# A change to a kernel

A Trainium2 kernel in raw Bass for eight cores. Each change is traced through the code before it is run; then its result is given, and at the end why.

## The inputs

The reference program's inputs, by name, type and shape, before any split over the cores:

~~~text
L0_attn_hidden_states: float32 [1, 2048, 128]
L0_attn_Wq: float32 [128, 128]
L0_attn_bq: float32 [128]
L0_attn_Wk: float32 [128, 128]
L0_attn_bk: float32 [128]
L0_attn_Wv: float32 [128, 128]
L0_attn_bv: float32 [128]
L0_attn_Wo: float32 [128, 128]
L0_attn_bo: float32 [128]
L0_attn_rel_W: float32 [3, 256]
L0_attn_rel_b: float32 [3]
L0_attn_logical_bias: float32 [16, 3]
L0_attn_gate_W: float32 [16, 128]
L0_attn_gate_b: float32 [16]
L0_ffn_Wr1: float32 [128, 64]
L0_ffn_br1: float32 [64]
L0_ffn_ln_scale: float32 [64]
L0_ffn_ln_bias: float32 [64]
L0_ffn_Wr2: float32 [64, 8]
L0_ffn_br2: float32 [8]
L0_ffn_W1: float32 [8, 128, 1024]
L0_ffn_b1: float32 [8, 1024]
L0_ffn_W2: float32 [8, 512, 128]
L0_ffn_b2: float32 [8, 128]
~~~

## The kernel

This version passes the check below. Parts that the changes do not touch are left out, as marked.

~~~python
from contextlib import ExitStack
from dataclasses import dataclass
import concourse.bass as bass
from concourse import mybir
F32 = mybir.dt.float32
F16 = mybir.dt.float16
I32 = mybir.dt.int32
ALU = mybir.AluOpType
ACT = mybir.ActivationFunctionType
AX_X = mybir.AxisListType.X
P = 128
NCORES = 8
S, D = 2048, 128
H, HD = 16, 8
# ... lines 15 to 17 left out
NS = 512
FC = S // NS
CT = NS // P
GROUPS, SIDES, GH = 4, 2, 2
SIDE = P // SIDES
PIECE = GH * HD
LOW_QUERIES, SHIFT_ROW, LOW_KEYS = PIECE, 2 * PIECE, 3 * PIECE
SHIFT_ROWS = 2 * GH
SHIFT_UNIT = 32.0
UQ = P // GH
UNITS = OWN // UQ
# ... lines 29 to 35 left out
HALVES = 2
# ... lines 37 to 39 left out
VG, VH = 4, 2
VP = H // VH
VW = VH * HD + 1
# ... lines 43 to 50 left out
FIRST = [("ident", P), ("wkC", D), ("bkC", 1), ("wqS", GROUPS * P),
         ("bqS", GROUPS), ("qmask", 1), ("zmask", GH), ("relI", 3), ("relJ", 3), ("gateT", 2 * H), ("relb", 3),
         ("gateb", H), ("gateb2", HPS), ("bias", 3 * BH)]
LATER = [("wvT", D), ("woT", GH * D), ("bv", VP * HD), ("bo", D), ("diag", IB), ("wr1", R1), ("br1", R1), ("lns", R1), ("lnb", R1),
         ("wr2", E), ("br2", E), ("b2", D), ("before", E * E), ("b1", E * 2 * FT)]
AT, n = {}, 0
for _name, _w in FIRST + LATER:
    AT[_name] = slice(n, n + _w)
# ... lines 59 to 62 left out
def build(nc, x, consts, w1, w2, out):
# ... lines 64 to 66 left out
    with ctx:
        def sb(name, shape, dt, c=ctx):
            return c.enter_context(nc.sbuf_tensor(name, shape, dt))
        def sem(name, c=ctx):
            return c.enter_context(nc.semaphore(name))
        psS = ctx.enter_context(nc.psum_tensor("psS", [P, 2, 2 * NS], F32))
        psO = ctx.enter_context(nc.psum_tensor("psO", [P, NS], F32))
        psM = ctx.enter_context(nc.psum_tensor("psM", [P, 2, NS], F32))
        psX = ctx.enter_context(nc.psum_tensor("psX", [P, NS], F32))
        banks = [psS[:, 0, 0:NS], psS[:, 0, NS:], psS[:, 1, 0:NS], psS[:, 1, NS:],
                 psO[:, :], psM[:, 0, :], psM[:, 1, :], psX[:, :]]
# ... lines 78 to 108 left out
def variance_and_bits(nc, dve, done, eps, g, t):
    variance_with_eps(nc, done, eps, g, slice(t, t + 1))
# ... lines 111 to 137 left out
def layer(nc, sb, sem, g):
    C, xs, banks, cst = g["C"], g["xs"], g["banks"], g["cst"]
    psS, psO, psM, psX = g["psS"], g["psO"], g["psM"], g["psX"]
    stats, mv, rstd, offset = g["stats"], g["mv"], g["rstd"], g["offset"]
    p_dram, a_dram, w1, w2, out = g["p_dram"], g["a_dram"], g["w1"], g["w2"], g["out"]
    with ExitStack() as ctx:
# ... lines 144 to 147 left out
        V = sb("V", [P, T, H // VH, VW], F32, ctx)
# ... lines 149 to 151 left out
        zm = sb("zm", [P, GH], F16, ctx)
        qum = sb("qum", [P, GROUPS, OWN], F16, ctx)
        qud = sb("qud", [P, GROUPS, OWN], F16, ctx)
        qb = sb("qb", [P, UNITS, GROUPS, GH, UQ], F16, ctx)
# ... lines 156 to 182 left out
        osb = sb("osb", [P, VH * P], F32, ctx)
        den = sb("den", [P, VH, VG], F32, ctx)
        att = sb("att", [P, VP, HD], F32, ctx)
        attT = sb("attT", [VP * HD, GH, P], F32, ctx)
# ... lines 187 to 209 left out
        names = ["first", "later", "bn", "rs", "xn", "xn_act", "tr", "xt", "kc", "kh", "kl", "units", "w_small", "w_q",
# ... lines 211 to 213 left out
                 "exps", "av", "osb", "o_ps", "den", "att", "attb", "aT_ps", "aT", "y_ps", "bo", "y", "st",
# ... lines 215 to 220 left out
        for half in range(HALVES):
            s[f"k_in{half}"] = sem(f"a_k_in{half}", ctx)
            for w in range(P // UQ):
                for v in range(SIDES):
                    s[f"st_in{half}{w}{v}"] = sem(f"a_st_in{half}{w}{v}", ctx)
                    if half:
                        s[f"st_late{half}{w}{v}"] = sem(f"a_st_late{half}{w}{v}", ctx)
        for w in range(P // UQ):
# ... lines 229 to 233 left out
        UB = UQ // IB // SIDES
        ST_INS = 16 * 2
        W2_PIECES = 4
        QSCALE = float(HD) ** -0.5
# ... lines 238 to 249 left out
        def cols(c):
            return slice(c * NS, (c + 1) * NS)
        def unit(n):
            return divmod(n, P // UQ)
        def relation_sums(t, c):
            half, at = divmod(c, FC // HALVES)
            return prob[:, t, half, :, at * NS:(at + 1) * NS]
# ... lines 257 to 260 left out
        WHOLE = slice(0, CW)
        QUARTERS = (slice(0, NS), slice(NS, CW))
        def place(t, c, cols=None):
            return 2 * (0 if (t, c) == (0, 0) else 3 + c if t == 1 else 1 + QUARTERS.index(cols))
        max_banks = (psM[:, 0, :], psM[:, 1, :], psX[:, :])
# ... lines 266 to 269 left out
        with nc.Block() as block:
            @block.sync
            def _(sp):
# ... lines 273 to 276 left out
                def stack_keys(half):
                    sp.wait_ge(s["kl"], 2 * (half + 1))
                    here = slice(half * CW, (half + 1) * CW)
                    for first, part in ((0, kh), (LOW_QUERIES, kh), (LOW_KEYS, kl)):
                        for v in range(SIDES):
                            sp.dma_start(kst[v * SIDE + first:v * SIDE + first + PIECE, :, here],
                                         part[v * SIDE:(v + 1) * SIDE, here]).then_inc(s[f"k_in{half}"], 16)
# ... lines 284 to 287 left out
                def write_parts(t, c, w, cols=WHOLE):
                    k, mine = half_of(t, c), slice(w * UQ, (w + 1) * UQ)
                    sp.dma_start(p_dram[k, mine, :, cols], pp[mine, k % 2, :, cols]).then_inc(s[f"p_out{w}"], 16)
                def read_stack(t, c, w, written, cols=WHOLE, landed="st_in"):
                    k, mine = half_of(t, c), slice(w * UQ, (w + 1) * UQ)
                    whole = p_dram[k, mine, :, cols].rearrange("(b v i) a n -> v (i a) b n", v=SIDES, i=IB)
                    high = p_dram[k, mine, 0:4:2, cols].rearrange("(b v i) r n -> v (i r) b n", v=SIDES, i=IB)
                    blocks = slice(w * UB, (w + 1) * UB)
# ... lines 296 to 320 left out
                def load_w1(e):
# ... lines 322 to 330 left out
                    for half in range(2):
                        here = slice(half * F, (half + 1) * F)
                        sp.dma_start(w1raw[e % 2][:, here], w1[e, :, here]).then_inc(s[f"w1_in{e % 2}{half}"], 16)
                    sp.wait_ge(s[f"w1_in{e % 2}0"], 16 * (e // 2 + 1))
                def load_w2(i):
# ... lines 336 to 339 left out
                    some = slice(i * E // W2_PIECES, (i + 1) * E // W2_PIECES)
# ... lines 341 to 346 left out
                for half in range(HALVES):
                    sp.wait_ge(s[f"k_in{half}"], K_INS)
# ... lines 349 to 397 left out
            def _(pool):
# ... lines 399 to 404 left out
                nc.gpsimd.tensor_tensor(wnat[:, 0:2], C("relI")[:, 0:2], C("relI")[:, 2:3].to_broadcast([P, 2]),
                                        ALU.subtract).then_inc(s["w_nat"], 1)
                nc.gpsimd.tensor_copy(wnat[:, 2:], C("gateT")).then_inc(s["w_nat"], 1)
                nc.gpsimd.tensor_tensor(drb[:, :], C("relb")[:, 0:2], C("relb")[:, 2:3].to_broadcast([P, 2]),
                                        ALU.subtract).then_inc(s["w_nat"], 1)
                J = C("relJ")
                nc.gpsimd.tensor_tensor(dJ[:, 0:2], J[:, 0:2], J[:, 2:3].to_broadcast([P, 2]), ALU.subtract).then_inc(s["w_small"], 1)
                nc.gpsimd.tensor_tensor(dJ[:, 2:3], J[:, 1:2], J[:, 0:1], ALU.subtract).then_inc(s["w_small"], 1)
                L = C("bias").rearrange("p (r h) -> p r h", h=BH)
                nc.gpsimd.tensor_tensor(dL[:, 0:2, :], L[:, 0:2, :], L[:, 2:3, :].to_broadcast([P, 2, BH]),
# ... lines 415 to 425 left out
                nc.gpsimd.memset(V[:, :, :, VW - 1:VW], 1.0).then_inc(s["v_ones"], 1)
# ... lines 427 to 429 left out
                def diagonal(n):
                    t, w = unit(n)
                    blocks = slice(n * UB, (n + 1) * UB)
                    rows = slice(w * UB * H, (w + 1) * UB * H)
                    nc.gpsimd.tensor_tensor(
                        acur[:, t, rows, :],
                        ast[:, blocks, :].rearrange("p b (h a) -> p (b h) a", a=1).to_broadcast([P, UB * H, IB]),
                        diag[:, :].rearrange("p (a i) -> p a i", a=1).to_broadcast([P, UB * H, IB]),
# ... lines 438 to 457 left out
                def queries(n):
                    full = [P, GROUPS, GH, UQ]
                    mine = qud[:, :, n * UQ:(n + 1) * UQ]
                    nc.gpsimd.tensor_tensor(qb[:, n], mine.rearrange("p g (a i) -> p g a i", a=1).to_broadcast(full),
                                            zm[:, :].rearrange("p (a z b) -> p a z b", a=1, b=1).to_broadcast(full),
# ... lines 463 to 467 left out
                for r in range(2):
                    nc.gpsimd.tensor_tensor(gated[:, :, r, :], gate, dL[:, r:r + 1, 0:H].to_broadcast([P, QT, H]),
                                            ALU.mult).then_inc(s["gate"], 1)
                nc.gpsimd.tensor_tensor(gtop[:, :, :], gate2, dL[:, 2:3, H:].to_broadcast([P, UNITS, HPS]),
                                        ALU.mult).then_inc(s["gate"], 1)
                pool.wait_ge(s["gate"], 3)
                for t in range(QT):
                    twice = gated[:, t, :, :].rearrange("p r (a h) -> p r a h", a=1).to_broadcast([P, 2, 2, H])
                    nc.gpsimd.tensor_copy(gparts[:, 0, t], twice).then_inc(s["gparts"], 1)
                for t in range(QT):
                    twice = gated[:, t, :, :].rearrange("p r (a h) -> p r a h", a=1).to_broadcast([P, 2, 2, H])
# ... lines 479 to 500 left out
                nc.gpsimd.tensor_tensor(xs[:, 0:QT, :], xs[:, 0:QT, :],
                                        C("bo").rearrange("p (a d) -> p a d", a=1).to_broadcast([P, QT, D]),
# ... lines 503 to 506 left out
                def split_w1(e):
                    raw = w1raw[e % 2]
                    for half in range(2):
                        pool.wait_ge(s[f"w1_in{e % 2}{half}"], 16 * (e // 2 + 1))
# ... lines 511 to 527 left out
            def _(act):
                act.dma_start(cst[:, 0:N_FIRST], g["consts"][:, 0:N_FIRST]).then_inc(s["first"], 16)
                act.preload_act_table_set("natural_log_exp_and_others")
                def root(c):
                    rough_root(nc, act, s["rs"], g, slice(CT * c, CT * (c + 1)), ROOT_STEPS * c)
                def normalize(c):
                    act.wait_ge(s["rs"], ROOT_STEPS * (c + 1))
                    for t in range(CT * c + ON_DVE, CT * (c + 1)):
                        nc.scalar.activation(xn[:, t, :], xs[:, t, :], ACT.Identity, bias=offset[:, t:t + 1],
                                             scale=rstd[:, t:t + 1]).then_inc(s["xn_act"], 1)
# ... lines 538 to 574 left out
                def values(c):
                    act.wait_ge(s["v_ps"], c + 1)
                    nc.scalar.copy(V[:, CT * c:CT * (c + 1), :, 0:VW - 1],
                                   banks[VALUES[c % 2]].rearrange("p (t g n) -> p t g n", t=CT, g=H // VH)).then_inc(s["v"], 1)
                root(0)
                normalize(0)
                root(1)
                tokens(0)
                normalize(1)
# ... lines 584 to 586 left out
                normalize(2)
                root(3)
                normalize(3)
# ... lines 590 to 611 left out
                def top_columns(n):
# ... lines 613 to 615 left out
                    for z in range(GH):
                        half = slice(z * UQ, (z + 1) * UQ)
                        nc.scalar.activation(
                            shpad[half, :, :].rearrange("p g (v r) -> p g v r", v=SIDES)[:, :, :, SHIFT_ROW + GH + z],
                            gtop[half, n, :].rearrange("p (g v) -> p g v", v=SIDES), ACT.Copy,
                            scale=-1.0).then_inc(s["sh_top"], 1)
                def shift_rows(n):
# ... lines 623 to 625 left out
                    nc.scalar.activation(qb[row:row + SHIFT_ROWS, n].rearrange("p g z i -> p (g z i)"),
                                         psX[row:row + SHIFT_ROWS, :], ACT.Copy,
# ... lines 628 to 638 left out
                def copy_outputs(n):
# ... lines 640 to 642 left out
                    nc.scalar.copy(osb[:, :], psO[:, 0:VH * P]).then_inc(s["osb"], 1)
                def copy_transposed(n):
# ... lines 645 to 648 left out
                    nc.scalar.copy(attT[:, :, w * UQ:(w + 1) * UQ],
                                   psX[0:VP * HD, 2 * P:3 * P].rearrange("p (z i) -> p z i", z=GH)).then_inc(s["aT"], 1)
                def copy_tokens(t):
# ... lines 652 to 655 left out
                def column_root(roots):
                    rough_root(nc, act, s[roots], g, slice(0, 1))
# ... lines 658 to 685 left out
                beside.update({ROUTE_AT["copy_tokens"]: (copy_tokens, 0), ROUTE_AT["router_gelu"]: (router_gelu, 0),
                               ROUTE_AT["copy_hidden"]: (copy_hidden, 0), ROUTE_AT["sigmoid"]: (sigmoid, 0),
                               ROUTE_AT["token_statistics"] + 1: (column_root, "rs0"),
                               ROUTE_AT["router_statistics"] + 1: (column_root, "hrs0")})
                for k in range(STEPS):
# ... lines 691 to 694 left out
                    if n > 0 and j == OUT_TRANSPOSE_AT - 1:
# ... lines 696 to 705 left out
                beside = {LAST_AT["copy_transposed"]: copy_transposed, LAST_AT["copy_tokens"]: copy_tokens,
# ... lines 707 to 713 left out
            def _(dve):
                def statistics(c):
# ... lines 716 to 725 left out
                    return slice(CT * c, CT * (c + 1))
                def normalize(c):
                    tiles = slice(CT * c, CT * (c + 1))
                    dve.wait_ge(s["rs"], ROOT_STEPS * c + 6)
                    nc.vector.scalar_tensor_tensor(offset[:, tiles], mv[:, tiles, 0], -1.0, rstd[:, tiles], ALU.mult,
                                                   ALU.mult).then_inc(s["rs"], 1)
                    for t in range(CT * c, CT * c + ON_DVE):
                        nc.vector.tensor_scalar(xn[:, t, :], xs[:, t, :], mv[:, t, 0:1], rstd[:, t:t + 1],
                                                ALU.subtract, ALU.mult).then_inc(s["xn"], 1)
                def root(c):
                    newton_root(nc, dve, s["rs"], g, slice(CT * c, CT * (c + 1)), ROOT_STEPS * c)
# ... lines 737 to 742 left out
                for c in range(FC):
                    if c + 1 < FC:
                        tiles = statistics(c + 1)
                    if c == 3:
                        low_keys(0)
                    root(c)
                    normalize(c)
                    if c + 1 < FC:
                        variance_with_eps(nc, s["rs"], LN_EPS, g, tiles)
                low_keys(1)
                dve.wait_ge(s["w_small"], 4)
                nc.vector.scalar_tensor_tensor(dL[:, 2, :], dL[:, 0, :], 0.0, dL[:, 1, :], ALU.max, ALU.max).then_inc(s["w_top"], 1)
                dve.wait_ge(s["nat_ps"], 1)
                dve.wait_ge(s["w_nat"], 3)
                nat = banks[NATURAL][:, 0:QT * (2 + H)].rearrange("p (t n) -> p t n", t=QT)
                nc.vector.tensor_tensor(alpha[:, :, :], nat[:, :, 0:2],
                                        drb[:, :].rearrange("p (a n) -> p a n", a=1).to_broadcast([P, QT, 2]),
                                        ALU.add).then_inc(s["nat"], 1)
                nc.vector.tensor_tensor(gate, nat[:, :, 2:],
                                        C("gateb").rearrange("p (a n) -> p a n", a=1).to_broadcast([P, QT, H]),
                                        ALU.add).then_inc(s["nat"], 1)
                nat2 = banks[NATURAL][:, P:P + UNITS * HPS].rearrange("p (n h) -> p n h", n=UNITS)
                nc.vector.tensor_tensor(gate2, nat2,
                                        C("gateb2").rearrange("p (a n) -> p a n", a=1).to_broadcast([P, UNITS, HPS]),
                                        ALU.add).then_inc(s["nat"], 1)
                dve.wait_ge(s["nat"], 1)
                nc.vector.tensor_scalar(turn[:, :, 0:2], alpha[:, :, :], -1.0, None, ALU.mult).then_inc(s["turn"], 1)
                nc.vector.tensor_tensor(turn[:, :, 2], alpha[:, :, 1], alpha[:, :, 0], ALU.subtract).then_inc(s["turn"], 1)
                nc.vector.tensor_tensor(turn[:, :, 3], alpha[:, :, 0], alpha[:, :, 1], ALU.subtract).then_inc(s["turn"], 1)
                for gr in range(GROUPS):
                    dve.wait_ge(s["qum"], gr // 2 * 2 + 2)
                    nc.vector.scalar_tensor_tensor(qud[:, gr, :], banks[OWN_QUERIES[gr // 2]][:, gr % 2 * OWN:(gr % 2 + 1) * OWN],
                                                   bqs[:, gr:gr + 1], qum[:, gr, :], ALU.add,
                                                   ALU.subtract).then_inc(s["qud"], 1)
                def sums(c):
                    dve.wait_ge(s["ex"], EXPS * c + 4)
                    a = relation_sums(0, c)
                    nc.vector.tensor_tensor(a, a, ex[:, 0, c % 2, :, :], ALU.add).then_inc(s["add0"], 1)
                    dve.wait_ge(s["add0"], c + 1)
                    nc.vector.tensor_scalar(a, a, CAP, None, ALU.min).then_inc(s["sum0"], 1)
                def cap(c):
                    dve.wait_ge(s["add_last"], c - FC // HALVES + 1)
                    a = relation_sums(0, c)
                    nc.vector.tensor_scalar(a, a, CAP, None, ALU.min).then_inc(s["sum0"], 1)
                def maxima(lo, hi):
                    for m in range(lo, min(hi, MAXS)):
                        dve.wait_ge(s["mxs"], m + 1)
                        nc.vector.reduce_max(mx[:, m:m + 1], psM[:, m % 2, :], AX_X).then_inc(s["mxused"], 1)
                def maximum(job):
                    if job.first:
                        dve.wait_ge(s["sh"], GH * job.unit)
                    dve.wait_ge(s["mxs"], job.done)
                    nc.vector.reduce_max(mx[:, job.m:job.m + 1], max_banks[job.bank], AX_X).then_inc(s["mxused"], 1)
                def shift(n):
                    dve.wait_ge(s["mxused"], MAXS * (n + 1))
                    dve.wait_ge(s["zero_sh"], 1)
                    if n > 0:
                        dve.wait_ge(s["sh_ps"], n)
                    for z in range(GH):
                        half = slice(z * UQ, (z + 1) * UQ)
                        nc.vector.tensor_reduce(
                            shpad[half, :, :].rearrange("p g (v r) -> p g v r", v=SIDES)[:, :, :, SHIFT_ROW + z],
                            mx[half, :].rearrange("p (c g v) -> p g v c", c=FC, v=SIDES), AX_X, ALU.max,
                            negate=True).then_inc(s["sh"], 1)
                def shift_rows(n):
                    dve.wait_ge(s["sh_ps"], n + 1)
                    dve.wait_ge(s["qb"], n + 1)
# ... lines 810 to 831 stand in the diff
                    nc.vector.tensor_tensor(xs[:, t, :], xs[:, t, :], psX[:, 3 * P:], ALU.add).then_inc(s["y"], 1)
                    dve.wait_ge(s["y"], t + 1)
                    nc.vector.bn_stats(stats[:, t, :], xs[:, t, :]).then_inc(s["st"], 1)
                def token_statistics(t):
                    dve.wait_ge(s["st"], t + 1)
                    nc.vector.bn_aggr(mv[:, t, :], stats[:, t, :]).then_inc(s[f"ag{t}"], 1)
                    dve.wait_ge(s[f"ag{t}"], 1)
                    if t == 0:
                        variance_with_eps(nc, s["rs0"], LN_EPS, g, slice(0, 1))
                    else:
                        variance_and_bits(nc, dve, s[f"rs{t}"], LN_EPS, g, t)
                def token_root(t):
                    guess_root(nc, dve, s[f"rs{t}"], g, t)
                def normalize_tokens(t):
                    dve.wait_ge(s[f"rs{t}"], ROOTED_STEPS[t])
                    nc.vector.tensor_scalar(xn2[:, t, :], xs[:, t, :], mv[:, t, 0:1], rstd[:, t:t + 1],
                                            ALU.subtract, ALU.mult).then_inc(s["xn2"], 1)
                def low_tokens(t):
                    dve.wait_ge(s["x_hi"], t + 1)
                    nc.vector.tensor_tensor(xp[:, 1, t, :], xT2[:, t, :], xp[:, 0, t, :], ALU.subtract).then_inc(s["x_lo"], 1)
                def router_statistics(t):
                    dve.wait_ge(s["h_ps"], t + 1)
                    done = s[f"h{t}"]
                    nc.vector.tensor_tensor(hr[:, t, :], banks[ROUTE[t]][:, P:P + R1], C("br1"), ALU.add).then_inc(done, 1)
                    dve.wait_ge(done, 1)
                    nc.vector.bn_stats(stats[:, t, :], hr[:, t, :]).then_inc(done, 1)
                    dve.wait_ge(done, 2)
                    dve.wait_ge(s["xn2"], t + 1)
                    nc.vector.bn_aggr(mv[:, t, :], stats[:, t, :]).then_inc(done, 1)
                def router_variance(t):
                    dve.wait_ge(s[f"h{t}"], 3)
                    if t == 0:
                        variance_with_eps(nc, s["hrs0"], ROUTER_EPS, g, slice(0, 1))
                    else:
                        variance_and_bits(nc, dve, s[f"hrs{t}"], ROUTER_EPS, g, t)
                def router_root(t):
                    guess_root(nc, dve, s[f"hrs{t}"], g, t)
                def normalize_router(t):
                    done, h = s[f"h{t}"], hr[:, t, :]
                    dve.wait_ge(s[f"hrs{t}"], ROOTED_STEPS[t])
                    nc.vector.tensor_scalar(h, h, mv[:, t, 0:1], rstd[:, t:t + 1], ALU.subtract, ALU.mult).then_inc(done, 1)
                    dve.wait_ge(done, 4)
                    nc.vector.tensor_tensor(h, h, C("lns"), ALU.mult).then_inc(done, 1)
                    dve.wait_ge(done, 5)
                    nc.vector.tensor_tensor(h, h, C("lnb"), ALU.add).then_inc(done, 1)
                def before_gelu():
                    done, h = s["h0"], hr[:, 0, :]
                    dve.wait_ge(done, 6)
                    nc.vector.tensor_tensor(hu[:, :], h, h, ALU.mult).then_inc(done, 1)
                    dve.wait_ge(done, 7)
                    nc.vector.tensor_scalar(hu[:, :], hu[:, :], GELU_CUBE, 1.0, ALU.mult, ALU.add).then_inc(done, 1)
                    dve.wait_ge(done, 8)
                    nc.vector.tensor_tensor(hu[:, :], hu[:, :], h, ALU.mult).then_inc(done, 1)
                def after_gelu():
                    done = s["h0"]
                    dve.wait_ge(s["gelu_exp"], 1)
                    nc.vector.tensor_scalar(hu[:, :], hu[:, :], 1.0, CAP, ALU.add, ALU.min).then_inc(done, 1)
                    dve.wait_ge(done, 10)
                    nc.vector.reciprocal(hu[:, :], hu[:, :]).then_inc(done, 1)
                    dve.wait_ge(done, 11)
                    nc.vector.tensor_tensor(hg[:, 0, :], hr[:, 0, :], hu[:, :], ALU.mult).then_inc(s["hg0"], 1)
                def rank(t):
                    done, l = s[f"r{t}"], lgt[:, t, :]
                    dve.wait_ge(s["l_ps"], t + 1)
                    if t > 0:
# ... lines 897 to 899 left out
                    mine = l.rearrange("p (e a) -> p e a", a=1).to_broadcast([P, E, E])
                    other = l.rearrange("p (a e) -> p a e", a=1).to_broadcast([P, E, E])
# ... lines 902 to 907 left out
                    nc.vector.tensor_tensor(flat(same), flat(same), C("before"), ALU.mult).then_inc(done, 1)
# ... lines 909 to 918 left out
                def compare(t):
                    done, l = s[f"r{t}"], lgt[:, t, :]
                    dve.wait_ge(done, 8)
                    nc.vector.reduce_sum(row[:, t:t + 1], apart[:, t, :], AX_X).then_inc(done, 1)
                    dve.wait_ge(done, 9)
                    nc.vector.scalar_tensor_tensor(apart[:, t, :], l, 2.0, row[:, t:t + 1].to_broadcast([P, E]), ALU.mult,
                                                   ALU.subtract).then_inc(done, 1)
                def weigh(t):
                    done, a = s[f"r{t}"], apart[:, t, :]
                    dve.wait_ge(s["sig"], t + 1)
                    if t == 0:
                        nc.vector.tensor_scalar(a, a, 1.0, CAP, ALU.add, ALU.min).then_inc(done, 1)
                        dve.wait_ge(done, 11)
                        nc.vector.reciprocal(a, a).then_inc(done, 1)
                    else:
                        nc.vector.tensor_scalar(a, a, 0.5, 0.5, ALU.mult, ALU.add).then_inc(done, 2)
                    dve.wait_ge(done, 12)
                    nc.vector.tensor_tensor(wts[:, t, :], a, chosen[:, t, :], ALU.mult).then_inc(s[f"w{t}"], 1)
                    dve.wait_ge(s[f"w{t}"], 1)
                    nc.vector.tensor_scalar(down_wts[:, t, :], wts[:, t, :], 1.0 / WSCALE, None, ALU.mult).then_inc(s["wd"], 1)
                def copy_weights(t):
                    dve.wait_ge(s["wT_ps"], t + 1)
                    nc.vector.tensor_copy(wtT[:, t, :], banks[ROUTE[t]][0:E, 0:P]).then_inc(s["wT"], 1)
                def add_b2(t):
                    dve.wait_ge(s["b2_ps"], t + 1)
                    if t > 0:
                        dve.wait_ge(s["acc"], B2_BEFORE)
                    nc.vector.tensor_tensor(xs[:, t, :], xs[:, t, :], banks[ROUTE[t]][:, 2 * P:3 * P], ALU.add).then_inc(s["b2_in"], 1)
                def gated_hidden(n):
                    t, e, ft, to = hidden(n)
                    dve.wait_ge(s["x1ps"], n + 1)
                    dve.wait_ge(s["gl"], n + 1)
                    if ft == 0 and to >= 2:
                        dve.wait_ge(s["yps"], to - 1)
                    nc.vector.scalar_tensor_tensor(hid[:, to % 2, ft, :], banks[X1_BANKS[n % PACE]][:, 0:P],
                                                   b1s[:, e, ft:ft + 1], G[:, n % PACE, :], ALU.add,
                                                   ALU.mult).then_inc(s["hd"], 1)
                def gather(to):
                    t, e = divmod(to, E)
                    dve.wait_ge(s["yps"], to + 1)
                    if e == 0:
                        dve.wait_ge(s["wd"], t + 1)
                    if to in (0, B2_BEFORE):
                        dve.wait_ge(s["b2_in"], t + 1)
                    else:
                        dve.wait_ge(s["acc"], to)
                    nc.vector.scalar_tensor_tensor(xs[:, t, :], banks[SUM_BANK][:, 0:P], down_wts[:, t, e:e + 1], xs[:, t, :],
                                                   ALU.mult, ALU.add).then_inc(s["acc"], 1)
                sums(0)
                low_keys(2)
                maxima(0, 2)
                low_keys(3)
                sums(1)
                maxima(2, CAP_AT[0])
                cap(2)
                maxima(CAP_AT[0], CAP_AT[1])
                cap(3)
                maxima(CAP_AT[1], MAXS)
                shift(0)
                shift_rows(0)
                dve.wait_ge(s["v"], FC)
                nc.vector.memset(psO[:, :], 0.0).then_inc(s["zero_o"], 1)
                for k in range(STEPS):
                    n, j = divmod(k, T)
                    if n + 1 < UNITS and j == SHIFT_AT:
                        shift(n + 1)
                    for job in MAXIMA_AT[k]:
                        maximum(job)
# ... lines 987 to 993 stand in the diff
                        token_statistics(0)
                    if k == ROUTE_AT["token_root"]:
                        improve_column(nc, dve, s["rs0"], g, 0)
                    if k == ROUTE_AT["normalize_tokens"]:
                        normalize_tokens(0)
                    if k == ROUTE_AT["low_tokens"]:
                        low_tokens(0)
                    if k == ROUTE_AT["router_statistics"]:
                        router_statistics(0)
                        router_variance(0)
                    if k == ROUTE_AT["normalize_router"]:
                        improve_column(nc, dve, s["hrs0"], g, 0)
                        normalize_router(0)
                        before_gelu()
                    if k == ROUTE_AT["after_gelu"]:
                        after_gelu()
                    if k == ROUTE_AT["rank"]:
                        rank(0)
                        count(0)
                        choose(0)
                        compare(0)
                    if k == ROUTE_AT["weigh"]:
                        weigh(0)
                copy_weights(0)
                add_b2(0)
                last = QT - 1
                beside = {LAST_AT["residual"]: residual, LAST_AT["token_statistics"]: token_statistics,
                          LAST_AT["token_root"]: token_root, LAST_AT["normalize_tokens"]: normalize_tokens,
                          LAST_AT["low_tokens"]: low_tokens, LAST_AT["router_statistics"]: router_statistics,
                          LAST_AT["router_variance"]: router_variance, LAST_AT["router_root"]: router_root,
                          LAST_AT["normalize_router"]: normalize_router, LAST_AT["rank"]: rank, LAST_AT["count"]: count,
                          LAST_AT["choose"]: choose, LAST_AT["compare"]: compare, LAST_AT["weigh"]: weigh,
                          LAST_AT["copy_weights"]: copy_weights, LAST_AT["add_b2"]: add_b2}
                for n in range(HIDDEN):
                    t, e, ft, to = hidden(n)
                    gated_hidden(n)
                    if n == LAST_AT["normalize"]:
                        normalize(UNITS - 1)
                    if n in beside:
                        beside[n](last)
                    if ft == FT - 2 and to > 0:
                        gather(to - 1)
                gather(QT * E - 1)
            @block.tensor
            def _(pe):
                pe.wait_ge(s["first"], 16)
                def tokens(c):
                    for t in range(CT * c, CT * (c + 1)):
                        i = t - CT * c
                        if i < ON_DVE:
                            pe.wait_ge(s["xn"], ON_DVE * c + i + 1)
                        else:
                            pe.wait_ge(s["xn_act"], (CT - ON_DVE) * c + i - ON_DVE + 1)
                        if c >= 2 and t == CT * c:
                            pe.wait_ge(s["xt"], c - 1)
                        ins = nc.tensor.transpose(banks[TRANSPOSED[c % 2]][:, t % CT * P:(t % CT + 1) * P], xn[:, t, :], C("ident"))
                    ins.then_inc(s["tr"], 1)
                def keys(c):
                    pe.wait_ge(s["xt"], c + 1)
                    nc.tensor.matmul(banks[KEYS[c]], C("wkC"), xT[:, cols(c)], start=True, stop=True).then_inc(s["kc"], 1)
                def natural():
                    pe.wait_ge(s["w_nat"], 3)
                    for t in range(QT):
                        ins = nc.tensor.matmul(banks[NATURAL][:, t * (2 + H):(t + 1) * (2 + H)], xT[:, t * P:(t + 1) * P],
                                               wnat[:, 0:2 + H], start=True, stop=True)
                    for n in range(UNITS):
                        for z in range(GH):
                            ins = nc.tensor.matmul(banks[NATURAL][z * UQ:(z + 1) * UQ, P + n * HPS:P + (n + 1) * HPS],
                                                   xT[:, n * UQ:(n + 1) * UQ],
# ... lines 1063 to 1088 left out
                def max_product(n, m, out):
                    c, gr, v = max_of(m)
                    side = slice(v * SIDE, (v + 1) * SIDE)
# ... lines 1092 to 1108 left out
                def shift_transpose(n):
# ... lines 1110 to 1112 left out
                    pe.wait_ge(s["sh"], GH * (n + 1))
                    pe.wait_ge(s["sh_top"], GH * (n + 1))
                    for gr in range(GROUPS):
                        ins = nc.tensor.transpose(psX[:, gr * P:(gr + 1) * P], shpad[:, gr, :], C("ident"))
# ... lines 1117 to 1119 left out
                def bias(k, block, v, own):
# ... lines 1121 to 1124 left out
                    side, b, at = slice(rows * SIDE, rows * SIDE + ROWS), w * UB + block, (SIDES * block + rows) * IB
# ... lines 1126 to 1157 left out
                def product(k, gr, v):
                    n, j = divmod(k, T)
                    side = slice(v * SIDE, (v + 1) * SIDE)
# ... lines 1161 to 1190 left out
                def times_v(k):
# ... lines 1192 to 1195 left out
                    for a in range(VP // VG):
                        for r in range(VG):
                            at = a * VG + r
                            ins = nc.tensor.matmul(psO[32 * r:32 * r + VW, a * P:(a + 1) * P], V[:, j, at, :],
# ... lines 1200 to 1202 left out
                def outputs(n):
# ... lines 1204 to 1206 left out
                    for a in range(VP // VG):
                        ins = nc.tensor.transpose(psX[:, a * P:(a + 1) * P], osb[:, a * P:(a + 1) * P], C("ident"))
                    ins.then_inc(s["o_ps"], 1)
                def out_transpose(n):
                    pe.wait_ge(s["attb"], n + 1)
                    nc.tensor.transpose(psX[0:VP * HD, 2 * P:3 * P], att[:, :, :].rearrange("p h d -> p (h d)"),
                                        C("ident")).then_inc(s["aT_ps"], 1)
                def out_project(t):
                    pe.wait_ge(s["aT"], 2 * (t + 1))
                    wo = C("woT").rearrange("p (z d) -> p z d", z=GH)
                    for z in range(GH):
                        ins = nc.tensor.matmul(psX[:, 3 * P:], attT[:, z, :], wo[0:VP * HD, z, :], start=z == 0, stop=z == GH - 1)
# ... lines 1219 to 1241 left out
                def up(n):
# ... lines 1243 to 1251 left out
                    for half, done, used, bank in ((1, "x2ps", "gl", X2_BANKS[n % PACE]), (0, "x1ps", "hd", X1_BANKS[n % PACE])):
                        if n >= PACE:
                            pe.wait_ge(s[used], n - PACE + 1)
                        here = slice(half * F + ft * P, half * F + (ft + 1) * P)
# ... lines 1256 to 1321 left out
                pe.wait_ge(s["ex"], EXPS * FC)
                keep_busy(BUSY_BANKS[1], WARM[1])
                shift_transpose(0)
                keep_busy(BUSY_BANKS[1], WARM[2])
                for k in range(2):
                    own_biases(k)
                beside = {ROUTE_AT["transpose_tokens"]: transpose_tokens, ROUTE_AT["router_hidden"]: router_hidden,
                          ROUTE_AT["transpose_hidden"]: transpose_hidden, ROUTE_AT["router_logits"]: router_logits}
                for k in range(STEPS):
                    n, j = divmod(k, T)
                    jobs = MAXIMA_AT[k]
                    if k > 1 and jobs:
                        scores_beside_maxima(k, *jobs[:SIDES])
                        jobs = jobs[SIDES:]
                    else:
                        if k > 1:
                            other_biases(k - 1)
                            own_biases(k)
                        products(k)
                        if k == 0:
                            other_biases(0)
                        for job in jobs[:SIDES]:
                            maximum(job)
                        jobs = jobs[SIDES:]
                    if k == 2:
                        pe.wait_ge(s["zero_o"], 1)
                    if k > 1:
                        times_v(k - 2)
                    for job in jobs:
                        maximum(job)
                    if n > 0 and j == OUTPUTS_AT:
                        outputs(n - 1)
                    if n > 0 and j == OUT_TRANSPOSE_AT:
                        out_transpose(n - 1)
                    if n > 0 and n % 2 == 0 and j == PROJECT_AT:
                        out_project(n // 2 - 1)
                    if n + 1 < UNITS and j == SHIFT_AT:
                        shift_transpose(n + 1)
                    if k in beside:
                        beside[k](0)
                other_biases(STEPS - 1)
                times_v(STEPS - 2)
                up(0)
                times_v(STEPS - 1)
                transpose_weights(0)
                up(1)
                weighted_b2(0)
                outputs(UNITS - 1)
                beside = {LAST_AT["out_transpose"]: out_transpose, LAST_AT["out_project"]: out_project,
                          LAST_AT["transpose_tokens"]: transpose_tokens, LAST_AT["router_hidden"]: router_hidden,
                          LAST_AT["transpose_hidden"]: transpose_hidden, LAST_AT["router_logits"]: router_logits,
                          LAST_AT["transpose_weights"]: transpose_weights, LAST_AT["weighted_b2"]: weighted_b2}
                for n in range(2, HIDDEN):
                    t, e, ft, to = hidden(n)
                    up(n)
                    if to > 0:
                        for part in DOWN_AT[ft]:
                            down(to - 1, part)
                    if n in beside:
                        beside[n](UNITS - 1 if n == LAST_AT["out_transpose"] else QT - 1)
                for part in range(FT):
                    down(QT * E - 1, part)
def x_view(x):
    return x.rearrange("(t p) d -> p t d", p=P)
# ... lines 1386 to 1392 stand in the diff
@dataclass
class Maximum:
    unit: int
    m: int
    bank: int
    first: bool
    free: int
    done: int
def maxima_jobs():
    at, done, used = [[] for _ in range(STEPS)], MAXS, [MAXS - 1, MAXS, 0]
    for n in range(1, UNITS):
        begin = 0 if n == 1 else T * (n - 2) + SHIFT_AT
        lone = LONE_AT if n == 1 else ()
        pairs = PAIRS - len(lone) // SIDES
        for p in range(pairs):
            k = begin + p
            places = [(SIDES * p + v, v) for v in (1, 0)]
            if k in lone:
                places.append((SIDES * pairs + lone.index(k), THIRD))
            for m, bank in places:
                done += 1
                at[k].append(Maximum(n, m, bank, not at[k] and p == 0, used[bank], done))
# ... lines 1415 to 1421 stand in the diff
LAST_AT = {"normalize": 1, "out_transpose": 4, "copy_transposed": 4, "out_project": 5, "residual": 5, "token_statistics": 6,
           "token_root": 7, "normalize_tokens": 13, "transpose_tokens": 15, "copy_tokens": 15, "low_tokens": 16,
           "router_hidden": 17, "router_statistics": 17, "router_variance": 18, "router_root": 19, "normalize_router": 25,
           "router_gelu": 27, "transpose_hidden": 29, "copy_hidden": 29, "router_logits": 31, "rank": 31, "count": 32,
           "choose": 33, "compare": 34, "sigmoid": 36, "weigh": 37, "transpose_weights": 40, "copy_weights": 40,
           "weighted_b2": 43, "add_b2": 43}
CAP_AT = (24, 29)
WARM = (1, 3, 4, 0)
B2_BEFORE = (LAST_AT["add_b2"] - 2) // FT
DOWN_AT = ((), (0, 1), (2, 3), ())
_NAMES = ["attn_Wq", "attn_bq", "attn_Wk", "attn_bk", "attn_Wv", "attn_bv", "attn_Wo", "attn_bo", "attn_rel_W",
          "attn_rel_b", "attn_logical_bias", "attn_gate_W", "attn_gate_b", "ffn_Wr1", "ffn_br1", "ffn_ln_scale",
          "ffn_ln_bias", "ffn_Wr2", "ffn_br2", "ffn_b1", "ffn_b2"]
def kernel(**inputs):
    import numpy as np
    import concourse.bacc as bacc
    from concourse.bass_utils import run_bass_kernel_spmd
    g = {n: np.asarray(inputs["L0_" + n]) for n in _NAMES}
    packed = np.zeros((P, N_CONST), np.float32)
    def put(name, a):
        packed[:, AT[name]] = a
    put("wvT", g["attn_Wv"].T)
    def by_tile(a):
        return a.reshape(SIDES, GROUPS, GH, HD, -1)
    put("wkC", by_tile(g["attn_Wk"]).transpose(0, 2, 3, 1, 4).reshape(D, D).T)
    put("bkC", by_tile(g["attn_bk"]).transpose(0, 2, 3, 1, 4).reshape(D, 1))
    wo = g["attn_Wo"].T.reshape(VP, GH, HD, D).transpose(0, 2, 1, 3)
    packed[:VP * HD, AT["woT"]] = wo.reshape(VP * HD, GH * D)
    def by_side(a):
        return a.reshape(SIDES, GROUPS, GH, -1).transpose(2, 1, 0, 3)
    gate_w = by_side(g["attn_gate_W"]).reshape(H, D)
    put("gateT", np.concatenate([g["attn_gate_W"], gate_w]).T)
    put("relI", g["attn_rel_W"][:, :D].T)
    put("relJ", g["attn_rel_W"][:, D:].T)
    wq = by_tile(g["attn_Wq"]).reshape(SIDES, GROUPS, PIECE, D).transpose(1, 0, 2, 3)
    bq = by_tile(g["attn_bq"]).reshape(SIDES, GROUPS, PIECE, 1).transpose(1, 0, 2, 3)
    wq_rows = np.zeros((GROUPS, SIDES, 4, PIECE, D), np.float32)
    bq_rows = np.zeros((GROUPS, SIDES, 4, PIECE, 1), np.float32)
    for piece in (0, 1, 3):
        wq_rows[:, :, piece] = wq
        bq_rows[:, :, piece] = bq
    put("wqS", wq_rows.reshape(GROUPS * P, D).T)
    put("bqS", bq_rows.reshape(GROUPS, P).T)
    low = np.zeros((SIDES, 4, PIECE), np.float32)
    low[:, 1] = 1
    put("qmask", low.reshape(P, 1))
    put("zmask", np.tile(np.repeat(np.eye(GH, dtype=np.float32), HD, axis=0), (P // PIECE, 1)))
    put("gateb2", np.repeat(by_side(g["attn_gate_b"]).reshape(GH, HPS), UQ, axis=0))
    bias = g["attn_logical_bias"]
    sides = np.repeat(by_side(bias).reshape(GH, HPS, 3).transpose(0, 2, 1), UQ, axis=0)
    put("bias", np.concatenate([np.broadcast_to(bias.T, (P, 3, H)), sides], 2).reshape(P, -1))
    bv = g["attn_bv"].reshape(VP, GH, HD).transpose(1, 0, 2)
    put("bv", np.repeat(bv.reshape(GH, VP * HD), UQ, axis=0))
    for name, src in (("bo", "attn_bo"), ("relb", "attn_rel_b"), ("gateb", "attn_gate_b"),
                      ("br1", "ffn_br1"), ("lns", "ffn_ln_scale"), ("lnb", "ffn_ln_bias"), ("br2", "ffn_br2")):
        put(name, g[src][None, :])
    put("ident", np.eye(P, dtype=np.float32))
    eye = np.eye(IB, dtype=np.float32)
    side_rows = np.zeros((SIDE, IB), np.float32)
    side_rows[0:WHOLE_ROWS] = np.repeat(eye, 4, axis=0)
    side_rows[WHOLE_ROWS:ROWS] = np.repeat(eye, 2, axis=0)
    put("diag", np.tile(side_rows, (SIDES, 1)))
    put("wr1", g["ffn_Wr1"])
    packed[:R1, AT["wr2"]] = g["ffn_Wr2"]
    packed[:E, AT["b2"]] = g["ffn_b2"]
# ... lines 1487 to 1498 left out
~~~

## The check

Each version is built for the chip and then run in the instruction-level simulator with its race detector on. The run must end, and the outputs must be finite and agree with the reference within bounds. A version can fail by a data race, a semaphore race, a deadlock, NaN or inf, wrong values, a read of memory that it has not written, or a refusal by the build. The simulator fills memory that was never written with NaN and refuses most reads of bytes that still belong to an earlier tile.

## Change 1, to the kernel above

~~~diff
--- before.py
+++ after.py
@@ -810,22 +810,29 @@
                     nc.vector.tensor_scalar(qb[SHIFT_ROW:SHIFT_ROW + SHIFT_ROWS, n].rearrange("p g z i -> p (g z i)"),
                                             psX[SHIFT_ROW:SHIFT_ROW + SHIFT_ROWS, :], 1.0 / SHIFT_UNIT, None,
                                             ALU.mult).then_inc(s["shrow"], 1)
-                def normalize(n):
+                def output_sums(n):
                     dve.wait_ge(s["o_ps"], n + 1)
                     if n > 0:
                         dve.wait_ge(s["aT_ps"], n)
+                    sums_of = psX[:, 0:VH * P].rearrange("p (a r w) -> p a r w", a=VP // VG, r=VG)[:, :, :, VW - 1]
+                    nc.vector.reciprocal(den[:, :, :], sums_of).then_inc(s["den"], 1)
+                def divide(n, z):
+                    dve.wait_ge(s["den"], n + 1)
                     v = psX[:, 0:VH * P].rearrange("p (a r w) -> p a r w", a=VP // VG, r=VG)
-                    nc.vector.reciprocal(den[:, :, :], v[:, :, :, VW - 1]).then_inc(s["den"], 1)
-                    dve.wait_ge(s["den"], n + 1)
-                    for z in range(GH):
-                        half = slice(z * UQ, (z + 1) * UQ)
-                        nc.vector.tensor_tensor(att[half, :, :].rearrange("p (a r) d -> p a r d", a=VP // VG),
-                                                v[half, :, :, z * HD:(z + 1) * HD],
-                                                den[half, :, :].rearrange("p a (r b) -> p a r b", b=1)
-                                                .to_broadcast([UQ, VP // VG, VG, HD]), ALU.mult).then_inc(s["att"], 1)
+                    half = slice(z * UQ, (z + 1) * UQ)
+                    nc.vector.tensor_tensor(att[half, :, :].rearrange("p (a r) d -> p a r d", a=VP // VG),
+                                            v[half, :, :, z * HD:(z + 1) * HD],
+                                            den[half, :, :].rearrange("p a (r b) -> p a r b", b=1)
+                                            .to_broadcast([UQ, VP // VG, VG, HD]), ALU.mult).then_inc(s["att"], 1)
+                def add_bv(n):
                     dve.wait_ge(s["att"], GH * (n + 1))
                     a = att[:, :, :].rearrange("p h d -> p (h d)")
                     nc.vector.tensor_tensor(a, a, C("bv"), ALU.add).then_inc(s["attb"], 1)
+                def normalize(n):
+                    output_sums(n)
+                    for z in range(GH):
+                        divide(n, z)
+                    add_bv(n)
                 def residual(t):
                     dve.wait_ge(s["y_ps"], t + 1)
                     dve.wait_ge(s["bo"], 1)
@@ -987,7 +994,11 @@
                     if n + 1 < UNITS and j == SHIFT_AT:
                         shift_rows(n + 1)
                     if n > 0 and j == OUTPUTS_AT:
-                        normalize(n - 1)
+                        output_sums(n - 1)
+                    if n > 0 and OUTPUTS_AT < j <= OUTPUTS_AT + GH:
+                        divide(n - 1, j - OUTPUTS_AT - 1)
+                    if n > 0 and j == OUTPUTS_AT + GH + 1:
+                        add_bv(n - 1)
                     if n > 0 and n % 2 == 0 and j == PROJECT_AT:
                         residual(n // 2 - 1)
                     if k == ROUTE_AT["token_statistics"]:
@@ -1386,7 +1397,7 @@
 def max_of(m):
     c, rest = divmod(m, SIDES * GROUPS)
     return c, rest // SIDES, rest % SIDES
-OUTPUTS_AT, OUT_TRANSPOSE_AT, PROJECT_AT = 2, 4, 6
+OUTPUTS_AT, OUT_TRANSPOSE_AT, PROJECT_AT = 2, 6, 8
 SHIFT_AT = 14
 LONE_AT = (3, 6, 9, 12)
 THIRD = 2
@@ -1415,7 +1426,7 @@
                 used[bank] = done
     return at
 MAXIMA_AT = maxima_jobs()
-ROUTE_AT = {"token_statistics": 39, "token_root": 41, "normalize_tokens": 46, "transpose_tokens": 49, "copy_tokens": 49,
+ROUTE_AT = {"token_statistics": 41, "token_root": 43, "normalize_tokens": 46, "transpose_tokens": 49, "copy_tokens": 49,
             "low_tokens": 50, "router_hidden": 51, "router_statistics": 51, "normalize_router": 53, "router_gelu": 57,
             "after_gelu": 57, "transpose_hidden": 60, "copy_hidden": 60, "router_logits": 61, "rank": 61, "sigmoid": 63,
             "weigh": 63}
~~~

### Trace

1. The diff, hunk by hunk.
 - `normalize(n)` is split into `output_sums(n)` (reads psX sum columns, writes `den`, increments `den`), `divide(n, z)` (reads psX and `den`, writes half of `att`, increments `att`) and `add_bv(n)` (updates `att`, increments `attb`). A new `normalize` calls all of them.
 - The Vector loop spreads them: sums at j = 2, divides at j = 3 and 4, bv at j = 5.
 - `OUT_TRANSPOSE_AT` goes 4 to 6 and `PROJECT_AT` 6 to 8. These move Tensor, ScalarE and Vector calls on psX, `att`, `attT`.
 - `ROUTE_AT` moves `token_statistics` 39 to 41 and `token_root` 41 to 43. ScalarE's `column_root` key moves 40 to 42.

2. Sizes. `T` is S/P = 16. The shape of the run (2048 rows over eight cores) gives OWN = 256, so UNITS = 4, QT = 2 and STEPS = 64. The loop handles outputs of units 0, 1, 2 at n = 1, 2, 3; unit 3 goes through `normalize(UNITS - 1)` in the tail.

3. Operands of the split. `sums_of` is the same view as the former `v[:, :, :, VW - 1]`: psX columns 0 to 255, read as [P, 2, 4, 32] at index 16, giving [P, 2, 4], the shape of `den`. `divide` rebuilds the same `v`; z = 0 takes partitions 0-63 and columns 0:8, z = 1 takes 64-127 and 8:16. The shapes are [64, 2, 4, 8] throughout. One tensor input is PSUM and the other SBUF, within the Trainium skill's PSUM page, which allows VectorE at most one tensor input from PSUM. Each operand is legal.

4. Does every piece run exactly once per unit? At n = 1: k = 18 calls `output_sums(0)`. The condition `OUTPUTS_AT < j <= OUTPUTS_AT + GH` holds for j = 3, 4, so k = 19 gives z = 0 and k = 20 gives z = 1. `j == OUTPUTS_AT + GH + 1` is 5, so k = 21 calls `add_bv(0)`. At n = 2 the steps are 34 to 37, at n = 3 they are 50 to 53. The tail runs both z values itself. The semaphores reach den = 4, att = 8, attb = 4, as before.

5. Same-engine dependencies, now with other instructions in between. `divide` waits `den >= n + 1`: for unit 1, den >= 2, which only the second reciprocal can meet. `add_bv` waits `att >= GH * (n + 1)`: 2, 4, 6, 8. All increments of each semaphore come from Vector in program order. The next reciprocal overwrites `den` only after `add_bv` has waited for both divides, so their reads have finished. These chains remain ordered.

6. Can Tensor overwrite psX while a divide at j = 3 or 4 still reads it? Tensor's psX writes in the printed lines are `outputs` at j = 2, `out_transpose`, `out_project`, `shift_transpose` at j = 14 and maxima in bank `THIRD`. `out_transpose` starts with `pe.wait_ge(s["attb"], n + 1)`, and attb follows both divides. All later psX writes follow it on Tensor, whose matmuls complete in program order by the Trainium skill's tensor engine page.

7. Does a third-bank maximum fall between? `lone = LONE_AT if n == 1 else ()` with `begin = 0` places those at k = 3, 6, 9, 12, before k = 18. Unit 2's maxima run k = 14 to 29 and unit 3's k = 30 to 45, only with v = 0 or 1, in psM. So no psX write separates `outputs` from the divides.

8. ScalarE against Vector on the psX bank. `copy_transposed` reads psX columns 2P:3P. Its waits are left out, but what it reads follows `aT_ps`, which follows attb. Vector's next psX read on even n is `residual`, after `y_ps`; `out_project` waits `aT >= 2 * (t + 1)`, so ScalarE's read is finished. At n = 1, `shift_transpose` still follows `out_transpose` in the same order at j = 14; its head waits are left out and unchanged.

9. Reuse of `att`. `output_sums` keeps `aT_ps >= n`. For unit 1 it needs aT_ps >= 1, the transpose at k = 22, before sums at k = 34. The divides follow in program order, so overwriting `att` cannot meet the earlier transpose. The tail needs aT_ps >= 3, from k = 54; `outputs(UNITS - 1)` precedes the `up(2)` loop and supplies o_ps = 4.

10. Is there a deadlock at j = 6? Tensor k = 22 waits attb = 1. Vector produces it in k = 21 after its maxima for k = 19, 20 and 21, whose `mxs` come from Tensor steps no later than 21. At k = 21 `add_bv` waits nothing beyond these. ScalarE's call at `j == OUT_TRANSPOSE_AT - 1` is k = 21, one step ahead of Tensor, the same offset as 3 against 4. Tensor at k = 22 runs `times_v(20)` first; that needs exponentials of step 20, earlier in ScalarE's order. No cycle appears in printed lines.

11. The third unit overlaps routing. Vector k = 51: `divide(2, 0)`, then `router_statistics(0)` waits `h_ps` from Tensor k = 51, issued before Tensor's attb wait at k = 54. Vector k = 53: `add_bv(2)` precedes `improve_column` for hrs0, which can depend on ScalarE's k = 52 root but on none of its k = 53 work. Tensor at 54 is therefore released.

12. The projection. At k = 40 Tensor projects token tile 0, needing aT = 2 * 1: transposes of units 0 and 1 at k = 22 and 38. Vector's residual at k = 40 increments `st`. With `token_statistics` left at 39, `st >= 1` would come later in Vector's own program; it is now at 41, so the wait is met by an earlier call.

13. Root chain: Vector 41 writes the variance, ScalarE 42 runs `column_root`, Vector 43 runs `improve_column`, Vector 46 normalises. This is the former 39, 40, 41 shifted by two, and 46 is still later. `column_root` goes into `beside.update` at key 42. If the left-out dictionary already had 42, that entry would be replaced. Printed keys are 49, 52, 57, 60 and 63; the rest of that dictionary is left out, so nothing can be concluded.

14. Forecast. The riskiest new access is the divide's psX read two steps after the reciprocal, with Tensor running ahead; `pe.wait_ge(s["attb"], n + 1)` closes it. The order constraint at the first residual is met by 41 > 40. The only remaining doubt is the unseen dictionary keys. A pass is expected.

Verdict before the run: it passes the check (chance of passing: 90 in 100).

### Result

The version passed the check.

## Why change 1 passed

A near version deadlocked:

~~~text
DeadlockException: Deadlock detected!
simulate(): machine quiescent with 58 timeline(s) still parked — deadlock:
  core 0 I-1523: parked on SemWait { wait: SyncWait { sync_type: semaphore, id: 167, ant_name: Some("a_st"), wait_mode: sem_ge_imm, wait_value: Some(1), wait_reg: None }, receive_overhead_ns: 7 }
  core 0 I-232: parked on SemWait { wait: SyncWait { sync_type: semaphore, id: 198, ant_name: Some("a_acc"), wait_mode: sem_ge_imm, wait_value: Some(8), wait_reg: None }, receive_overhead_ns: 0 }
[cut]
~~~

From that version to this one:

~~~diff
--- before.py
+++ after.py
@@ -1427,5 +1427,5 @@
     return at
 MAXIMA_AT = maxima_jobs()
-ROUTE_AT = {"token_statistics": 39, "token_root": 41, "normalize_tokens": 46, "transpose_tokens": 49, "copy_tokens": 49,
+ROUTE_AT = {"token_statistics": 41, "token_root": 43, "normalize_tokens": 46, "transpose_tokens": 49, "copy_tokens": 49,
             "low_tokens": 50, "router_hidden": 51, "router_statistics": 51, "normalize_router": 53, "router_gelu": 57,
             "after_gelu": 57, "transpose_hidden": 60, "copy_hidden": 60, "router_logits": 61, "rank": 61, "sigmoid": 63,
~~~

The easiest place to break was the first residual. With `PROJECT_AT` at 8, `residual(n // 2 - 1)` for tile 0 runs on Vector at n = 2, j = 8, so k = 40. Inside it, `nc.vector.bn_stats(stats[:, t, :], xs[:, t, :]).then_inc(s["st"], 1)` gives the first count of `st`. `token_statistics(0)` opens with `dve.wait_ge(s["st"], t + 1)` on the same engine.

The near version called it at k = 39, one step before the call that raises `st`. Vector runs its own stream in order, so it waited for an increment standing behind the wait. The message fits: I-1523 is parked on `a_st` for value 1. The parked wait on `a_acc` for 8 is likely a consequence, since every `gather` comes after the main Vector loop. The rule comes from the code's order and is confirmed by the message.

`"token_statistics": 41` places the wait after k = 40, and `"token_root": 43` keeps Vector's `improve_column` behind ScalarE's `column_root`, whose key follows to 42. The old 39 was safe in the starting kernel because `PROJECT_AT` was 6, putting the residual at k = 38.

The split itself holds because `out_transpose` waits for `attb`. `add_bv` raises it only after both divides have raised `att`.

The trace in hindsight. The forecast was right. Step 12 decided it: it places the residual at k = 40 and says that with 39 "`st >= 1` would come later in Vector's own program". The near version's message confirms this with `a_st` at 1. Step 6 closes the other real risk through `attb`.

Step 2 inferred OWN = 256, because its line is left out. Step 7 used `PAIRS`, which is not printed. Steps 8 and 10 rested on left-out ScalarE waits and on an assumed order of its exponentials. Step 13 left a possible clash at key 42 open. The pass settles for the simulator that none of these breaks this version; a chip was not run.

To carry over. When a step constant that places a producer moves, compare it with every separately numbered step on the same engine that waits for the producer's semaphore. The increment must stand earlier in that engine's own stream than the wait.
